# A change to a kernel

A Trainium2 kernel in raw Bass. Each change is traced through the code before it is run; then its result is given, and at the end why.

## The inputs

The reference program's inputs, by name, type and shape:

~~~text
x: float32 [12500, 128]
src: int32 [212500]
dst: int32 [212500]
edge_type_9: int32 [212500]
L0_gnn_W_msg: float32 [128, 128]
L0_gnn_b_msg: float32 [128]
L0_gnn_W_ih: float32 [384, 128]
L0_gnn_W_hh: float32 [384, 128]
L0_gnn_b_ih: float32 [384]
L0_gnn_b_hh: float32 [384]
L1_gnn_W_msg: float32 [128, 128]
L1_gnn_b_msg: float32 [128]
L1_gnn_edge_embed: float32 [9, 128]
L1_gnn_W_ih: float32 [384, 128]
L1_gnn_W_hh: float32 [384, 128]
L1_gnn_b_ih: float32 [384]
L1_gnn_b_hh: float32 [384]
~~~

## The kernel

This version passes the check below. Parts that the changes do not touch are left out, as marked.

~~~python
from contextlib import ExitStack
import concourse.bass as bass
from concourse import mybir
ALU = mybir.AluOpType
ACT = mybir.ActivationFunctionType
AX = mybir.AxisListType
F32 = mybir.dt.float32
F16 = mybir.dt.float16
F8 = mybir.dt.float8e4
I32 = mybir.dt.int32
U32 = mybir.dt.uint32
NODES = 12500
EDGES = 212500
H = 128
TYPES = 9
TC = 12
NT = 125
NTILES = NODES // NT
WT = 4
WN = NT * WT
WINDOWS = NODES // WN
EC = 125
CHUNKS = EDGES // EC
STEPS = 5
EPS = 1e-5
FAR = 1 << 20
def general_path(nc, x, src, dst, etype, W0, W1, b0, b1, bm0, bm1, emb, out):
    with ExitStack() as ctx:
        def sb(name, shape, dt=F32):
            return ctx.enter_context(nc.sbuf_tensor(name, shape, dt))
        def psum(name, shape, dt=F32):
            return ctx.enter_context(nc.psum_tensor(name, shape, dt))
        def sem(name):
            return ctx.enter_context(nc.semaphore(name))
        rows = nc.dram_tensor("state", [NODES, H], F32, kind="Internal").ap()
        sums = nc.dram_tensor("edge_sums", [NODES, H + TC], F32, kind="Internal").ap()
# ... lines 37 to 65 left out
        agg = sb("agg", [H, WN])
        r_g = sb("r_g", [H, WN])
        z_g = sb("z_g", [H, WN])
        n_g = sb("n_g", [H, WN])
        t_g = sb("t_g", [H, WN])
        d_g = sb("d_g", [H, WN])
# ... lines 72 to 79 left out
        banks = [psum(f"bank{i}", [128, 512]) for i in range(8)]
# ... lines 81 to 84 left out
        def w_ih(layer, gate):
            return w_sb[:, layer, H * (1 + gate):H * (2 + gate)]
        def w_hh(layer, gate):
            return w_sb[:, layer, H * (4 + gate):H * (5 + gate)]
# ... lines 89 to 105 left out
            def _(pool):
                pool.memset(emb_sb[:, :, :], 0.0).then_inc(emb_zero, 1)
                pool.iota(iota_i[:, :], [[1, 128]], base=0, channel_multiplier=-1).then_inc(consts, 1)
# ... lines 109 to 128 left out
            def _(pool):
                pool.iota(iota_i[0:EC, 0:TC], [[1, TC]], base=0, channel_multiplier=0).then_inc(iota_ready, 1)
            @block.vector
            def _(dve):
                dve.wait_ge(iota_ready, 1)
                dve.tensor_copy(iota_t[:, :], iota_i[0:EC, 0:TC]).then_inc(vc, 1)
                dve.wait_ge(vc, 8)
        def take(eng, sem, n=1):
            eng.wait_ge(sem, n)
            eng.sem_inc(sem, -n)
# ... lines 139 to 146 left out
                def _(sp):
                    by_tile = sums.rearrange("(a p) f -> a p f", p=NT)
                    with sp.Fori(0, NTILES // 4) as a:
                        for t in range(4):
                            sp.dma_start(by_tile[a * 4 + t], zeros[:, :]).then_inc(zeroed, 16)
                        take(sp, zeroed, 64)
                    sp.sem_inc(sums_clear, 1)
# ... lines 154 to 198 left out
                def _(pe):
                    with pe.Fori(0, CHUNKS):
                        take(pe, idx_pe)
                        pe.transpose(banks[0][0:EC, 0:EC], out_f[:, 0:1].to_broadcast([EC, EC]), ident[0:EC, 0:EC]).then_inc(bcast, 1)
                        take(pe, same_ready)
                        pe.matmul(banks[1][0:EC, 0:H + TC], same[:, :], msg[:, :], start=True, stop=True).then_inc(sel_done, 1)
# ... lines 205 to 308 left out
P = 128
# ... lines 310 to 317 left out
JOB_COLS = -(-BLOCKS // P)
EXTRA = JOB_COLS
JC = JOB_COLS + 1
WJ = NTILES + WT
TILE = 512
class Fast:
    pass
def take(eng, sem, n=1):
    eng.wait_ge(sem, n)
    eng.sem_inc(sem, -n)
def find_jobs(nc, f, src, dst, etype):
    with ExitStack() as ctx:
        def sb(name, shape, dt=F32):
            return ctx.enter_context(nc.sbuf_tensor(name, shape, dt))
        def sem(name):
            return ctx.enter_context(nc.semaphore(name))
        banks = [ctx.enter_context(nc.psum_tensor(f"sort_bank{i}", [P, 512], F32)) for i in range(8)]
        bufs = [sb("keys_a", [P, COLS]), sb("keys_b", [P, COLS])]
        making = ExitStack()
        def made(name, dt=F32):
            return making.enter_context(nc.sbuf_tensor(name, [EC, CHUNKS], dt))
# ... lines 339 to 342 left out
        raw = [made(n, I32) for n in ("raw_from", "raw_to", "raw_kind")]
        fl = [made(f"fl{i}") for i in range(8)]
        integer, low = made("integer", I32), made("low", I32)
        keys_d = nc.dram_tensor("sorted_keys", [ROWS + 1, P], F32, kind="Internal").ap()
        firsts_d = nc.dram_tensor("first_keys", [ROWS], F32, kind="Internal").ap()
        edges_in, own, sign_ready = sem("edges_in"), sem("own"), sem("sign_ready")
        to_pe, on_psum, off_psum = sem("to_pe"), sem("on_psum"), sem("off_psum")
        own_n = 0
        key_u = bufs[0][:, :].bitcast(U32)
        with nc.Block() as block:
            @block.sync
            def _(sp):
                for t, d in zip(raw, (dst, src, etype)):
                    sp.dma_start(t[:, :], d).then_inc(edges_in, 16)
                sp.wait_ge(edges_in, 48)
            @block.gpsimd
# ... lines 359 to 364 stand in the diff
                def step(ins):
                    nonlocal n
                    n += 1
                    ins.then_inc(own, 1)
                    dve.wait_ge(own, n)
                def floor_div(out, x, d):
                    step(dve.tensor_scalar(fl[6][:, :], x, 0.5, 1.0 / d, ALU.add, ALU.mult))
# ... lines 372 to 374 left out
                    step(dve.tensor_tensor(out, out, fl[7][:, :], ALU.subtract))
                frm, to, kind, tile, window, tmp = (t[:, :] for t in fl[0:6])
# ... lines 377 to 404 left out
        NAT = COLS.bit_length() - 1
# ... lines 406 to 408 left out
        def pairs(buf, j, cols=slice(0, COLS)):
# ... lines 410 to 475 left out
            def _(pe):
                for turn, cur in enumerate(sources()):
                    for b in range(4):
                        pe.wait_ge(to_pe, turn * 4 + b + 1)
                        for i in range(4 * b, 4 * b + 4):
                            ins = pe.transpose(banks[b][:, (i % 4) * P:(i % 4 + 1) * P], bufs[cur][:, i * P:(i + 1) * P], f.ident[:, :])
                        ins.then_inc(on_psum, 1)
            @block.scalar
            def _(act):
                for turn, cur in enumerate(sources()):
                    for b in range(4):
                        act.wait_ge(on_psum, turn * 4 + b + 1)
                        act.copy(bufs[1 - cur][:, b * BANK:(b + 1) * BANK], banks[b][:, :]).then_inc(off_psum, 1)
# ... lines 489 to 498 left out
def cut_jobs(nc, f, sem, sb, banks):
# ... lines 500 to 516 left out
    sums = sb("sums", [P, 2])
    bad = sb("bad", [1, 2])
    stored, firsts_in, shifted_in = sem("stored_keys"), sem("firsts_in"), sem("shifted_in")
    iota_in, rows_ready, rows_in, rows2_in = sem("iota_in"), sem("rows_ready"), sem("rows_in"), sem("rows2_in")
    own, fields, turned, moved, total = sem("own2"), sem("fields"), sem("turned2"), sem("moved"), sem("total")
    field_used = sem("field_used")
    n_pads = KEYS - EDGES
    with nc.Block() as block:
# ... lines 525 to 622 left out
        def _(pe):
            m = 0
            for i in range(3):
                pe.wait_ge(fields, i + 1)
                for c0 in range(0, JC, 4):
                    if m >= 7:
                        pe.wait_ge(moved, m - 6)
                    for c in range(c0, min(c0 + 4, JC)):
                        ins = pe.transpose(banks[m % 7][:, (c - c0) * P:(c - c0 + 1) * P], field[:, c, :], f.ident[:, :])
                    ins.then_inc(turned, 1)
                    m += 1
            pe.matmul(banks[7][0:1, 0:2], f.ones[:, 0:1], sums[:, :], start=True, stop=True).then_inc(total, 1)
        @block.scalar
        def _(act):
            m = 0
            for i, out in enumerate((f.job_from, f.job_to, f.job_kind)):
                for c0 in range(0, JC, 4):
                    width = (min(c0 + 4, JC) - c0) * P
                    act.wait_ge(turned, m + 1)
                    act.activation(out[:, c0 * P:c0 * P + width], banks[m % 7][:, 0:width], ACT.Copy,
                                   bias=-1.0 if i == 0 else 0.0).then_inc(moved, 1)
                    m += 1
                    if m % -(-JC // 4) == 0:
                        act.wait_ge(moved, m)
                        act.sem_inc(field_used, 1)
GROUP = WT
GROUPS = NTILES // GROUP
LOAD = 10
LOADS = NTILES // LOAD
# ... lines 652 to 762 stand in the diff
def network(nc, f, x, xT, out):
    with ExitStack() as ctx:
        def sb(name, shape, dt=F32):
# ... lines 766 to 775 stand in the diff
        res, rows = sb("res_win", [NT, WT, H]), sb("rows_win", [NT, WT, H])
        stats, mv = sb("stats_win", [NT, WT, 6]), sb("mv_win", [NT, WT, 2])
        var, std, rstd = (sb(n + "_win", [NT, WT]) for n in ("var", "std", "rstd"))
        (h_in, res_in, sums_done, high_out, agg_ready, gates_done, rz_ready, pre_n, n_ready, new_ready, back_done,
         var_ready, std_ready, rows_ready, yT_done, yT_ready, msg_done, msg_ready, high_ready, rest_ready, state_out,
         rows_out, own) = (sem(n) for n in
            ("h_in", "res_in", "sums_done", "high_out", "agg_ready", "gates_done", "rz_ready", "pre_n", "n_ready", "new_ready",
             "back_done", "var_ready", "std_ready", "rows_ready", "yT_done", "yT_ready", "msg_done", "msg_ready", "high_ready",
             "rest_ready", "state_out", "rows_out", "own"))
        load_free = [sem(f"load_free{i}") for i in range(SLOTS)]
        load_in = [sem(f"load_in{i}") for i in range(SLOTS)]
        state_d = nc.dram_tensor("state_T", [H, NODES], F32, kind="Internal").ap()
        rows_d = nc.dram_tensor("normed_rows", [NODES, H], F32, kind="Internal").ap()
        def window(a, w):
            return a[:, bass.ds(w * WN, WN)]
        def pe_messages(pe, Lm, of):
            for t in range(WT):
                ins = pe.matmul(msg_ps[0:NT, t * H:(t + 1) * H], of[:, t * NT:(t + 1) * NT], f.w[:, Lm, 0:H], start=True, stop=True)
            ins.then_inc(msg_done, 1)
        def by_tile(ps):
            return ps[0:NT, :].rearrange("p (t f) -> p t f", t=WT)
        def dve_messages(dve, Lm, to, w):
            take(dve, msg_done)
            dve.drain()
            dve.tensor_tensor(msg[:, :, :], by_tile(msg_ps), f.b_msg[0:NT, Lm, :].unsqueeze(1).to_broadcast([NT, WT, H]), ALU.add).then_inc(msg_ready, 1)
            take(dve, high_ready)
            dve.tensor_tensor(rest[:, :, :], msg[:, :, :], to[0:NT, bass.ds(w * WT, WT), 0, :], ALU.subtract).then_inc(rest_ready, 1)
        def act_messages(act, to, w, then=None):
            take(act, msg_ready)
            act.copy(to[0:NT, bass.ds(w * WT, WT), 0, :], msg[:, :, :]).then_inc(high_ready, 1)
            if then:
# ... lines 807 to 837 stand in the diff
                ins = pe.transpose(bank[0:NT, t * H:(t + 1) * H], new[:, t * NT:(t + 1) * NT], f.ident[:, :])
            ins.then_inc(back_done, 1)
        def dve_moments(dve, bank):
            take(dve, back_done)
            take(dve, res_in, 16)
            dve.tensor_tensor(msg[:, :, :], res[:, :, :], by_tile(bank), ALU.add).then_inc(own, 1)
            take(dve, own)
            for t in range(WT):
                last = dve.bn_stats(stats[:, t, :], msg[:, t, :])
            last.then_inc(own, 1)
            take(dve, own)
            for t in range(WT):
                last = dve.bn_aggr(mv[:, t, :], stats[:, t, :])
            last.then_inc(own, 1)
            take(dve, own)
            dve.tensor_scalar(var[:, :], mv[:, :, 1], EPS, None, ALU.add).then_inc(var_ready, 1)
        def dve_normed(dve):
            take(dve, std_ready)
            dve.reciprocal(rstd[:, :], std[:, :]).then_inc(own, 1)
            take(dve, own)
            for t in range(WT):
                last = dve.tensor_scalar(rows[:, t, :], msg[:, t, :], mv[:, t, 0:1], rstd[:, t:t + 1], ALU.subtract, ALU.mult)
            last.then_inc(rows_ready, 1)
# ... lines 861 to 863 left out
        def act_sums(act, parity):
            take(act, sums_done)
            act.copy(high[:, :], sums_ps[parity][0][:, 0:WN]).then_inc(high_out, 1)
        def dve_sums(dve, parity):
            take(dve, high_out)
            dve.scalar_tensor_tensor(out=agg[:, :], in0=sums_ps[parity][1][:, 0:WN], scalar=1.0 / LOW, in1=high[:, :],
                                     op0=ALU.mult, op1=ALU.add).then_inc(agg_ready, 1)
        def first_messages():
            with nc.Block() as block:
                @block.sync
                def _(sp):
                    sp.dma_start(state_d, xT).then_inc(state_out, 16)
                    with sp.Fori(0, WINDOWS) as w:
                        take(sp, state_free)
                        sp.dma_start(h[:, :], window(xT, w)).then_inc(h_in, 16)
                @block.tensor
                def _(pe):
                    with pe.Fori(0, WINDOWS):
                        take(pe, h_in, 16)
                        pe_messages(pe, 0, h)
                @block.vector
                def _(dve):
                    dve.sem_inc(state_free, 1)
                    with dve.Fori(0, WINDOWS) as w:
                        dve_messages(dve, 0, msgs[0], w)
                        dve.sem_inc(state_free, 1)
                @block.scalar
                def _(act):
                    with act.Fori(0, WINDOWS) as w:
                        act_messages(act, msgs[0], w)
            with nc.Block() as block:
                @block.sync
                def _(sp):
                    take(sp, state_free)
                    take(sp, state_out, 16)
        state_free = sem("state_free")
        def advance(now, after_it, norm):
            Lm = 1 if norm else 0
            with nc.Block() as block:
                @block.sync
                def _(sp):
                    with sp.Fori(0, WINDOWS) as w:
                        for g in range(LOADS):
                            take(sp, load_free[g % SLOTS])
                            sp.dma_start(loads[g % SLOTS][:, :], f.tiles_d[w][:, g * LOAD * WORDS:(g + 1) * LOAD * WORDS]).then_inc(load_in[g % SLOTS], 16)
                    for free in load_free:
                        take(sp, free)
# ... lines 911 to 951 left out
                def _(act):
                    def load_state(w):
                        act.dma_start(h[:, :], window(state_d, w)).then_inc(h_in, 16)
                        if norm:
                            act.dma_start(res[:, :, :], windows_of(x)[w]).then_inc(res_in, 16)
                    def post(w, last=False):
                        def move():
                            act.dma_start(window(state_d, w), new[:, :]).then_inc(state_out, 16)
                            if norm:
                                act.dma_start(windows_of(rows_d)[w], rows[:, :, :]).then_inc(rows_out, 16)
                            if not last:
                                load_state(w + 1)
# ... lines 964 to 976 left out
                def _(dve):
                    def post(w):
                        dve.drain()
                        dve_gates(dve, 0)
                        if norm:
                            dve_moments(dve, gates_ps[2])
                            dve_normed(dve)
                            take(dve, yT_done)
                            dve.tensor_copy(new[:, :], turn_ps[:, 0:WN]).then_inc(yT_ready, 1)
                        dve_messages(dve, Lm, msgs[after_it], w)
                        take(dve, state_out, 16)
                        if norm:
                            take(dve, rows_out, 16)
                    dve_sums(dve, 0)
                    with dve.Fori(0, WINDOWS // 2) as pair:
                        post(pair * 2)
                        dve_sums(dve, 1)
# ... lines 994 to 1009 stand in the diff
        kind_sums, kindT = sb("kind_sums", [NT, GROUP, TC]), sb("kindT", [TC, WN])
        agg_msgs = sb("agg_msgs", [H, WN])
        tile_done, tile_out = [sem("tile_done_act"), sem("tile_done_dve")], [sem("tile_out_act"), sem("tile_out_dve")]
        ident_ready = sem("ident_ready")
        kinds_ready, kindT_done, kindT_ready, embed_done, agg_full = (
            sem(n) for n in ("kinds_ready", "kindT_done", "kindT_ready", "embed_done", "agg_full"))
        turn, (high_ps, low_ps) = banks[2:4], sums_ps[0]
        L = 1
        with nc.Block() as block:
            @block.sync
            def _(sp):
                by_node = f.tiles_d.rearrange("w p c -> p w c")
# ... lines 1022 to 1028 stand in the diff
            @block.tensor
            def _(pe):
                def transpose_tile(k):
                    w, a = divmod(k, WT)
                    if k % (PART * WT) == 0:
                        take(pe, load_in[w // PART], 16)
                    if k >= 2:
                        take(pe, tile_out[k % 2])
                    for g in range(GROUP):
                        counts = strips[w // PART][0:NT, w % PART, g, :].bitcast(F8)[:, a * NT:(a + 1) * NT]
                        ins = pe.matmul(turn[k % 2][0:NT, g * NT:(g + 1) * NT], counts, ident16[:, :], start=True, stop=True)
                    ins.then_inc(tile_done[k % 2], 1)
                def products(k):
                    for half, ps in enumerate((high_ps, low_ps)):
                        ins = pe.matmul(ps[:, 0:WN], msgs[1][0:NT, k, half, :], turned[k % 4][:, :], start=k == 0, stop=k == NTILES - 1)
                    return ins
                def after(k):
                    if k == KINDS_TURN:
                        take(pe, kinds_ready)
                        for g in range(GROUP):
                            ins = pe.transpose(gates_ps[0][0:TC, g * NT:(g + 1) * NT], kind_sums[:, g, :], f.ident[0:NT, 0:NT])
                        ins.then_inc(kindT_done, 1)
                    if k == EMBED:
                        take(pe, kindT_ready)
                        pe.matmul(gates_ps[1][:, 0:WN], f.emb[:, :], kindT[:, :], start=True, stop=True).then_inc(embed_done, 1)
# ... lines 1054 to 1058 left out
                def window_sums(first):
# ... lines 1060 to 1079 left out
            def _(act):
                def load_state(v):
                    act.dma_start(h[:, :], window(state_d, v)).then_inc(h_in, 16)
                    act.dma_start(res[:, :, :], windows_of(rows_d)[v]).then_inc(res_in, 16)
                def after(k, v, last=False):
# ... lines 1085 to 1088 left out
                    if k == GATES + 10:
                        take(act, pre_n)
                        act.activation(n_g[:, :], t_g[:, :], ACT.Tanh, bias=f.b[:, L, 3:4]).then_inc(n_ready, 1)
# ... lines 1092 to 1098 left out
                def tiles(v=None):
                    for k in range(0, NTILES, 2):
                        take(act, tile_done[0])
                        act.copy(turned[k % 4][:, :], turn[0][0:NT, 0:WN]).then_inc(tile_out[0], 1)
                        if v is not None:
                            after(k, v)
                    act_sums(act, 0)
                load_state(0)
                tiles()
                with act.Fori(1, WINDOWS) as v:
                    tiles(v - 1)
                for k in range(0, NTILES, 2):
                    after(k, WINDOWS - 1, True)
            @block.vector
            def _(dve):
                def after(k):
                    if k == KINDS_TURN + 3:
                        take(dve, kindT_done)
                        dve.tensor_copy(kindT[:, :], gates_ps[0][0:TC, 0:WN]).then_inc(kindT_ready, 1)
                    if k == EMBED + 3:
                        take(dve, embed_done)
# ... lines 1120 to 1136 stand in the diff
                        dve_normed(dve)
                def sum_kinds():
                    dve.drain()
                    dve.tensor_reduce(kind_sums[:, :, :], kinds[:, :, :, :].rearrange("p w g t -> p g t w"), AX.X, ALU.add).then_inc(kinds_ready, 1)
                def tiles(post):
                    if post:
                        sum_kinds()
                    for k in range(1, NTILES, 2):
                        take(dve, tile_done[1])
                        dve.tensor_copy(turned[k % 4][:, :], turn[1][0:NT, 0:WN]).then_inc(tile_out[1], 1)
                        if (k + 1) % (PART * WT) == 0:
                            i = k // (PART * WT)
                            dve.drain()
                            dve.tensor_copy(kinds[:, i * PART:(i + 1) * PART, :, :],
                                            strips[i][0:NT, :, :, :].bitcast(F8)[:, :, :, WN:TILE]).then_inc(load_free[i], 1)
# ... lines 1152 to 1156 left out
                    dve.scalar_tensor_tensor(out=agg_msgs[:, :], in0=low_ps[:, 0:WN], scalar=1.0 / LOW, in1=high[:, :],
                                             op0=ALU.mult, op1=ALU.add).then_inc(agg_ready, 1)
                dve.tensor_copy(ident16[:, :], f.ident[0:NT, 0:NT]).then_inc(ident_ready, 1)
                for free in load_free:
                    dve.sem_inc(free, 1)
# ... lines 1162 to 1168 left out
def gnn_kernel(nc, x, xT, src, dst, etype, W0, W1, b0, b1, bm0, bm1, emb, out):
    with ExitStack() as ctx:
        f = Fast()
        def sb(name, shape, dt=F32):
            return ctx.enter_context(nc.sbuf_tensor(name, shape, dt))
        def sem(name):
            return ctx.enter_context(nc.semaphore(name))
        f.ident, f.zeros, f.ones = sb("f_ident", [P, P]), sb("f_zeros", [1, P]), sb("f_ones", [P, 1])
        f.general = sb("general", [1, 1], I32)
        f.tiles_d = nc.dram_tensor("adjacency", [WINDOWS, P, NTILES * WORDS], U32, kind="Internal").ap()
        f.w, f.b = sb("f_w", [H, 2, 7 * H]), sb("f_b", [H, 2, 7])
        f.b_msg, f.emb = sb("f_b_msg", [P, 2, H]), sb("f_emb", [TC, H])
        f.w_ih = lambda layer, gate: f.w[:, layer, H * (1 + gate):H * (2 + gate)]
        f.w_hh = lambda layer, gate: f.w[:, layer, H * (4 + gate):H * (5 + gate)]
        diff = sb("f_diff", [P, P], I32)
        diff_ready, zeroed, weights_in, made = sem("diff_ready"), sem("emb_zeroed"), sem("weights_in"), sem("made")
        with nc.Block() as block:
            @block.sync
            def _(sp):
                for i, (W, b, bm) in enumerate(((W0, b0, bm0), (W1, b1, bm1))):
                    sp.dma_start(f.w[:, i, :], W).then_inc(weights_in, 16)
                    sp.dma_start(f.b[:, i, :], b).then_inc(weights_in, 16)
                    sp.dma_start(f.b_msg[:, i, :], bm.to_broadcast([P, H])).then_inc(weights_in, 16)
# ... lines 1192 to 1195 left out
            def _(pool):
                pool.memset(f.emb[:, :], 0.0).then_inc(zeroed, 1)
                pool.iota(diff[:, :], [[1, P]], base=0, channel_multiplier=-1).then_inc(diff_ready, 1)
            @block.vector
            def _(dve):
                dve.memset(f.zeros[:, :], 0.0)
                dve.memset(f.ones[:, :], 1.0)
                dve.wait_ge(diff_ready, 1)
                dve.tensor_scalar(f.ident[:, :], diff[:, :], 0.0, None, ALU.is_equal).then_inc(made, 1)
# ... lines 1205 to 1220 stand in the diff
    import numpy as np
    import concourse.bacc as bacc
    from concourse import mybir
    from concourse.bass_utils import run_bass_kernel_spmd
    def weights(msg, ih, hh):
        return np.concatenate([np.asarray(a).T for a in (msg, ih, hh)], axis=1)
# ... lines 1227 to 1249 left out
~~~

## The check

Each version is built for the chip and then run in the instruction-level simulator with its race detector on. The run must end, and the outputs must be finite and agree with the reference within bounds. A version can fail by a data race, a semaphore race, a deadlock, NaN or inf, wrong values, a read of memory that it has not written, or a refusal by the build. The simulator fills memory that was never written with NaN and refuses most reads of bytes that still belong to an earlier tile.

## Change 1, to the kernel above

~~~diff
--- before.py
+++ after.py
@@ -359,6 +359,8 @@
             def _(pool):
                 pool.iota(lane[:, :], [[1, 1]], base=0, channel_multiplier=1).then_inc(sign_ready, 1)
                 pool.memset(bufs[0][:, :].bitcast(I32), PAD_CODE << CODE_SHIFT).then_inc(sign_ready, 1)
+                pool.wait_ge(sign_ready, 2)
+                pool.memset(f.msgs0[96:P, :, :, :], 0.0)
             @block.vector
             def _(dve):
                 n = 0
@@ -652,111 +654,6 @@
 SLOTS = 5
 BATCH = 8
 WORDS = TILE // 4
-def build(nc, f):
-    with ExitStack() as ctx:
-        def sb(name, shape, dt=F32):
-            return ctx.enter_context(nc.sbuf_tensor(name, shape, dt))
-        def sem(name):
-            return ctx.enter_context(nc.semaphore(name))
-        pair = [ctx.enter_context(nc.psum_tensor(f"tile_pair{i}", [P, 2, TILE], F32)) for i in range(2)]
-        col_i = sb("col_i", [P, TILE], I32)
-        col = sb("col", [P, TILE], F16)
-        col_b = sb("col_b", [P, P, BATCH], F16)
-        from_w, to_w, kind_w = (sb(n, [P, WJ], F16) for n in ("from_w", "to_w", "kind_w"))
-        to_f = sb("to_f", [P, WJ])
-        hot_from = [sb(f"hot_from{i}", [P, P, BATCH], F16) for i in range(3)]
-        hot_kind = [sb(f"hot_kind{i}", [P, BATCH, TC], F16) for i in range(3)]
-        hot_to = [sb(f"hot_to{i}", [P, WN], F16) for i in range(BATCH)]
-        strip = [sb(f"strip{i}", [P, GROUP * WORDS], U32) for i in range(SLOTS)]
-        iota_in, col_ready, own = sem("build_iota"), sem("col_ready"), sem("build_own")
-        hot_ready, hot_free = sem("hot_ready"), sem("hot_free")
-        pair_ready, pair_free = sem("pair_ready"), [sem("pair_free0"), sem("pair_free1")]
-        strip_ready, strip_free = sem("strip_ready"), sem("strip_free")
-        strip_out = [sem(f"strip_out{i}") for i in range(SLOTS)]
-        jobs = [(i, c) for i in range(WT) for c in (i, WT + i)] + [(i, WT + i) for i in range(WT, NTILES)]
-        batches = WJ // BATCH
-        ring = [b % 2 for b in range(batches - 1)] + [2]
-        with nc.Block() as block:
-            @block.gpsimd
-            def _(pool):
-                pool.iota(col_i[:, :], [[1, TILE]], base=0, channel_multiplier=0).then_inc(iota_in, 1)
-            @block.vector
-            def _(dve):
-                take(dve, iota_in)
-                dve.tensor_copy(col[:, :], col_i[:, :])
-                dve.tensor_copy(col_b[:, :, :], col_i[:, 0:P].unsqueeze(2).to_broadcast([P, P, BATCH])).then_inc(own, 1)
-                take(dve, own)
-                dve.sem_inc(hot_free, BATCH - 1)
-                with dve.Fori(0, WINDOWS) as w:
-                    dve.drain()
-                    for out, jobs_of in ((from_w, f.job_from), (kind_w, f.job_kind), (to_f, f.job_to)):
-                        dve.tensor_copy(out[:, 0:WT], jobs_of[:, bass.ds(w * WT + EXTRA * P, WT)])
-                        last = dve.tensor_copy(out[:, WT:WJ], jobs_of[:, bass.ds(w * NTILES, NTILES)])
-                    last.then_inc(own, 1)
-                    take(dve, own)
-                    for n, (_, c) in enumerate(jobs):
-                        b, i = divmod(n, BATCH)
-                        if i == 0:
-                            cols = slice(b * BATCH, (b + 1) * BATCH)
-                            dve.tensor_tensor(hot_from[ring[b]][:, :, :], col_b[:, :, :],
-                                              from_w[:, cols].unsqueeze(1).to_broadcast([P, P, BATCH]), ALU.is_equal)
-                            dve.tensor_tensor(hot_kind[ring[b]][:, :, :], col[:, 0:TC].unsqueeze(1).to_broadcast([P, BATCH, TC]),
-                                              kind_w[:, cols].unsqueeze(2).to_broadcast([P, BATCH, TC]), ALU.is_equal)
-                        take(dve, hot_free)
-                        dve.tensor_scalar(hot_to[i][:, :], col[:, 0:WN], to_f[:, c:c + 1], None, ALU.is_equal).then_inc(hot_ready, 1)
-                take(dve, hot_free, BATCH - 1)
-            @block.tensor
-            def _(pe):
-                with pe.Fori(0, WINDOWS):
-                    for n, (slot, c) in enumerate(jobs):
-                        b, i = divmod(c, BATCH)
-                        half = slot // 2 % 2
-                        out = pair[half][:, slot % 2, :]
-                        start = n == 0 or jobs[n - 1][0] != slot
-                        stop = n == WJ - 1 or jobs[n + 1][0] != slot
-                        if start and slot % 2 == 0:
-                            take(pe, pair_free[half])
-                        take(pe, hot_ready)
-                        lhs = hot_from[ring[b]][:, :, i]
-                        pe.matmul(out[:, WN:TILE], lhs, hot_kind[ring[b]][:, i, :], start=start, stop=stop,
-                                  skip_group_check=True).then_inc(hot_free, 1)
-                        ins = pe.matmul(out[:, 0:WN], lhs, hot_to[n % BATCH][:, :], start=False, stop=stop, skip_group_check=True)
-                        if stop and slot % 2 == 1:
-                            ins.then_inc(pair_ready, 1)
-            @block.scalar
-            def _(act):
-                act.sem_inc(pair_free[0], 1)
-                act.sem_inc(strip_free, SLOTS)
-                with act.Fori(0, WINDOWS):
-                    for g in range(GROUPS):
-                        take(act, strip_free)
-                        for half in range(2):
-                            take(act, pair_ready)
-                            words = strip[g % SLOTS][:, 2 * half * WORDS:2 * (half + 1) * WORDS]
-                            act.activation(words.bitcast(F8), pair[half][:, :, :].rearrange("p a b -> p (a b)"), ACT.Copy,
-                                           saturate=False).then_inc(strip_ready if half else pair_free[0], 1)
-                take(act, strip_free, SLOTS)
-            @block.sync
-            def _(sp):
-                sp.sem_inc(pair_free[1], 1)
-                with sp.Fori(0, WINDOWS) as w:
-                    def sent(g):
-                        take(sp, strip_out[g % SLOTS], 16)
-                        sp.sem_inc(strip_free, 1)
-                    for g in range(GROUPS):
-                        take(sp, strip_ready)
-                        sp.sem_inc(pair_free[1], 1)
-                        at = (w + g) % GROUPS * (GROUP * WORDS)
-                        sp.dma_start(f.tiles_d[w][:, bass.ds(at, GROUP * WORDS)], strip[g % SLOTS][:, :]).then_inc(strip_out[g % SLOTS], 16)
-                        if g >= SLOTS - 2:
-                            sent(g - SLOTS + 2)
-                    for g in range(GROUPS - SLOTS + 2, GROUPS):
-                        sent(g)
-        with nc.Block() as block:
-            @block.tensor
-            def _(pe):
-                take(pe, pair_free[0])
-                take(pe, pair_free[1])
 def windows_of(a):
     return a.rearrange("(w t p) f -> w p t f", t=WT, p=NT)
 LOW = 2048.0
@@ -766,10 +663,12 @@
             return ctx.enter_context(nc.sbuf_tensor(name, shape, dt))
         def sem(name):
             return ctx.enter_context(nc.semaphore("net_" + name))
-        banks = [ctx.enter_context(nc.psum_tensor(f"net_bank{i}", [P, TILE], F32)) for i in range(8)]
-        sums_ps, gates_ps = (banks[0:2], banks[2:4]), banks[4:8]
+        banks = [ctx.enter_context(nc.psum_tensor(f"net_bank{i}", [P, TILE], F32)) for i in range(4)]
+        pair = [ctx.enter_context(nc.psum_tensor(f"net_pair{i}", [P, 2, TILE], F32)) for i in range(2)]
+        halves = [[p[:, i, :] for i in range(2)] for p in pair]
+        sums_ps, gates_ps = (banks[0:2], halves[0]), banks[2:4] + halves[1]
         msg_ps, turn_ps = gates_ps[0], gates_ps[1]
-        msgs = [sb(f"messages{i}", [P, NTILES, 2, H], F16) for i in range(2)]
+        msgs = [f.msgs0, sb("messages1", [P, NTILES, 2, H], F16)]
         h, agg, high = sb("h_win", [H, WN]), sb("agg_win", [H, WN]), sb("high_win", [H, WN])
         r_g, z_g, n_g, t_g, d_g, new = (sb(n + "_win", [H, WN]) for n in ("r", "z", "n", "t", "d", "new"))
         msg, rest = sb("msg_win", [NT, WT, H]), sb("rest_win", [NT, WT, H])
@@ -807,31 +706,40 @@
                 then()
             take(act, rest_ready)
             act.activation(to[0:NT, bass.ds(w * WT, WT), 1, :], rest[:, :, :], ACT.Copy, scale=LOW)
-        def pe_gates(pe, L):
+        def pe_rz(pe, L):
             take(pe, h_in, 16)
             for g in range(2):
                 pe.matmul(gates_ps[g][:, 0:WN], f.w_ih(L, g), agg[:, :], start=True, stop=False)
-                pe.matmul(gates_ps[g][:, 0:WN], f.w_hh(L, g), h[:, :], start=False, stop=True)
-            pe.matmul(gates_ps[2][:, 0:WN], f.w_ih(L, 2), agg[:, :], start=True, stop=True)
-            pe.matmul(gates_ps[3][:, 0:WN], f.w_hh(L, 2), h[:, :], start=True, stop=True).then_inc(gates_done, 1)
+                ins = pe.matmul(gates_ps[g][:, 0:WN], f.w_hh(L, g), h[:, :], start=False, stop=True)
+            return ins
+        def pe_n(pe, L, ps_i, ps_h):
+            pe.matmul(ps_i[:, 0:WN], f.w_ih(L, 2), agg[:, :], start=True, stop=True)
+            return pe.matmul(ps_h[:, 0:WN], f.w_hh(L, 2), h[:, :], start=True, stop=True)
+        def pe_gates(pe, L):
+            pe_rz(pe, L)
+            pe_n(pe, L, *gates_ps[2:4]).then_inc(gates_done, 1)
         def act_gates(act, L):
             take(act, gates_done)
             act.activation(r_g[:, :], gates_ps[0][:, 0:WN], ACT.Sigmoid, bias=f.b[:, L, 1:2])
             act.activation(z_g[:, :], gates_ps[1][:, 0:WN], ACT.Sigmoid, bias=f.b[:, L, 2:3]).then_inc(rz_ready, 1)
             take(act, pre_n)
             act.activation(n_g[:, :], t_g[:, :], ACT.Tanh, bias=f.b[:, L, 3:4]).then_inc(n_ready, 1)
-        def dve_gates(dve, L):
-            take(dve, rz_ready)
-            dve.scalar_tensor_tensor(out=d_g[:, :], in0=gates_ps[3][:, 0:WN], scalar=f.b[:, L, 6:7], in1=r_g[:, :],
+        def dve_candidate(dve, L, ps_i, ps_h):
+            dve.scalar_tensor_tensor(out=d_g[:, :], in0=ps_h[:, 0:WN], scalar=f.b[:, L, 6:7], in1=r_g[:, :],
                                      op0=ALU.add, op1=ALU.mult).then_inc(own, 1)
             take(dve, own)
-            dve.tensor_tensor(t_g[:, :], d_g[:, :], gates_ps[2][:, 0:WN], ALU.add).then_inc(pre_n, 1)
+            dve.tensor_tensor(t_g[:, :], d_g[:, :], ps_i[:, 0:WN], ALU.add).then_inc(pre_n, 1)
+        def dve_new(dve):
             take(dve, n_ready)
             dve.tensor_tensor(d_g[:, :], h[:, :], n_g[:, :], ALU.subtract).then_inc(own, 1)
             take(dve, own)
             dve.tensor_tensor(t_g[:, :], d_g[:, :], z_g[:, :], ALU.mult).then_inc(own, 1)
             take(dve, own)
             dve.tensor_tensor(new[:, :], t_g[:, :], n_g[:, :], ALU.add).then_inc(new_ready, 1)
+        def dve_gates(dve, L):
+            take(dve, rz_ready)
+            dve_candidate(dve, L, *gates_ps[2:4])
+            dve_new(dve)
         def pe_back(pe, bank):
             take(pe, new_ready)
             for t in range(WT):
@@ -994,16 +902,213 @@
                         post(pair * 2 + 1)
                         dve_sums(dve, 0)
                     post(WINDOWS - 1)
+        def build_and_advance():
+            with ExitStack() as building:
+                def sb(name, shape, dt=F32):
+                    return building.enter_context(nc.sbuf_tensor(name, shape, dt))
+                col_i = sb("col_i", [P, TILE], I32)
+                col = sb("col", [P, TILE], F16)
+                col_b = sb("col_b", [P, P, BATCH], F16)
+                from_w, to_w, kind_w = (sb(n, [P, WJ], F16) for n in ("from_w", "to_w", "kind_w"))
+                to_f = sb("to_f", [P, WJ])
+                hot_from = [sb(f"hot_from{i}", [P, P, BATCH], F16) for i in range(3)]
+                hot_kind = [sb(f"hot_kind{i}", [P, BATCH, TC], F16) for i in range(3)]
+                hot_to = [sb(f"hot_to{i}", [P, WN], F16) for i in range(BATCH)]
+                strip = [sb(f"strip{i}", [P, GROUP * WORDS], U32) for i in range(SLOTS)]
+                group_msgs = [sb(f"group_msgs{i}", [P, GROUP, 2, H], F16) for i in range(SLOTS)]
+                (iota_in, b_own, hot_ready, hot_free, pair_ready, strip_ready, strip_free, strip_seen, summed, rz_done,
+                 rz_taken, n_done) = (sem(n) for n in (
+                    "iota_in", "b_own", "hot_ready", "hot_free", "pair_ready", "strip_ready", "strip_free", "strip_seen", "summed",
+                    "rz_done", "rz_taken", "n_done"))
+                pair_free = [sem("pair_free0"), sem("pair_free1")]
+                strip_out, group_in = ([sem(f"{n}{i}") for i in range(SLOTS)] for n in ("strip_out", "group_in"))
+                jobs = [(i, c) for i in range(WT) for c in (i, WT + i)] + [(i, WT + i) for i in range(WT, NTILES)]
+                batches = WJ // BATCH
+                ring = [b % 2 for b in range(batches - 1)] + [2]
+                BEHIND = 2
+                PE_RZ, PE_N, PE_MSG = 1, 5, 12
+                ACT_RZ, ACT_N, ACT_MSG = 2, 7, 13
+                DVE_RZ, DVE_N, DVE_NEW, DVE_MSG = 4, 7, 9, 15
+                with nc.Block() as block:
+                    @block.gpsimd
+                    def _(pool):
+                        pool.iota(col_i[:, :], [[1, TILE]], base=0, channel_multiplier=0).then_inc(iota_in, 1)
+                    @block.vector
+                    def _(dve):
+                        def window_jobs(w, post):
+                            dve.drain()
+                            for out, jobs_of in ((from_w, f.job_from), (kind_w, f.job_kind), (to_f, f.job_to)):
+                                dve.tensor_copy(out[:, 0:WT], jobs_of[:, bass.ds(w * WT + EXTRA * P, WT)])
+                                last = dve.tensor_copy(out[:, WT:WJ], jobs_of[:, bass.ds(w * NTILES, NTILES)])
+                            last.then_inc(b_own, 1)
+                            take(dve, b_own)
+                            for n, (slot, c) in enumerate(jobs):
+                                b, i = divmod(n, BATCH)
+                                if i == 0:
+                                    cols = slice(b * BATCH, (b + 1) * BATCH)
+                                    dve.tensor_tensor(hot_from[ring[b]][:, :, :], col_b[:, :, :],
+                                                      from_w[:, cols].unsqueeze(1).to_broadcast([P, P, BATCH]), ALU.is_equal)
+                                    dve.tensor_tensor(hot_kind[ring[b]][:, :, :], col[:, 0:TC].unsqueeze(1).to_broadcast([P, BATCH, TC]),
+                                                      kind_w[:, cols].unsqueeze(2).to_broadcast([P, BATCH, TC]), ALU.is_equal)
+                                take(dve, hot_free)
+                                dve.tensor_scalar(hot_to[i][:, :], col[:, 0:WN], to_f[:, c:c + 1], None, ALU.is_equal).then_inc(hot_ready, 1)
+                                if slot % GROUP == GROUP - 1 and (n == WJ - 1 or jobs[n + 1][0] != slot) and post:
+                                    after(slot // GROUP, w - 1)
+                        def after(g, w):
+                            if g == 0:
+                                dve_sums(dve, 0)
+                            if g == DVE_RZ:
+                                take(dve, rz_ready)
+                                dve.sem_inc(rz_taken, 1)
+                            if g == DVE_N:
+                                take(dve, n_done)
+                                dve_candidate(dve, 0, *gates_ps[0:2])
+                            if g == DVE_NEW:
+                                dve_new(dve)
+                            if g == DVE_MSG:
+                                dve_messages(dve, 0, msgs[1], w)
+                                take(dve, state_out, 16)
+                        take(dve, iota_in)
+                        dve.tensor_copy(col[:, :], col_i[:, :])
+                        dve.tensor_copy(col_b[:, :, :], col_i[:, 0:P].unsqueeze(2).to_broadcast([P, P, BATCH])).then_inc(b_own, 1)
+                        take(dve, b_own)
+                        dve.sem_inc(hot_free, BATCH - 1)
+                        window_jobs(0, False)
+                        with dve.Fori(1, WINDOWS) as w:
+                            window_jobs(w, True)
+                        take(dve, hot_free, BATCH - 1)
+                        for g in range(GROUPS):
+                            after(g, WINDOWS - 1)
+                    @block.tensor
+                    def _(pe):
+                        def tiles(g):
+                            for n, (slot, c) in enumerate(jobs):
+                                if slot // GROUP != g:
+                                    continue
+                                b, i = divmod(c, BATCH)
+                                half = slot // 2 % 2
+                                out = pair[half][:, slot % 2, :]
+                                start = n == 0 or jobs[n - 1][0] != slot
+                                stop = n == WJ - 1 or jobs[n + 1][0] != slot
+                                if start and slot % 2 == 0:
+                                    take(pe, pair_free[half])
+                                take(pe, hot_ready)
+                                lhs = hot_from[ring[b]][:, :, i]
+                                pe.matmul(out[:, WN:TILE], lhs, hot_kind[ring[b]][:, i, :], start=start, stop=stop,
+                                          skip_group_check=True).then_inc(hot_free, 1)
+                                ins = pe.matmul(out[:, 0:WN], lhs, hot_to[n % BATCH][:, :], start=False, stop=stop, skip_group_check=True)
+                                if stop and slot % 2 == 1:
+                                    ins.then_inc(pair_ready, 1)
+                        def sums(g):
+                            take(pe, strip_seen)
+                            take(pe, group_in[g % SLOTS], 16)
+                            for i in range(GROUP):
+                                counts = strip[g % SLOTS][0:NT, i * WORDS:(i + 1) * WORDS].bitcast(F8)[:, 0:WN]
+                                for half, ps in enumerate(sums_ps[0]):
+                                    ins = pe.matmul(ps[:, 0:WN], group_msgs[g % SLOTS][0:NT, i, half, :], counts,
+                                                    start=g == 0 and i == 0, stop=g == GROUPS - 1 and i == GROUP - 1)
+                            ins.then_inc(*((summed, 1) if g < GROUPS - 1 else (sums_done, 1)))
+                        def after(g):
+                            if g == 0:
+                                take(pe, agg_ready)
+                                pe.sem_inc(summed, 1)
+                            if g == PE_RZ:
+                                pe_rz(pe, 0).then_inc(rz_done, 1)
+                            if g == PE_N:
+                                take(pe, rz_taken)
+                                pe_n(pe, 0, *gates_ps[0:2]).then_inc(n_done, 1)
+                            if g == PE_MSG:
+                                take(pe, new_ready)
+                                pe_messages(pe, 0, new)
+                        def window_sums(post):
+                            for g in range(GROUPS):
+                                tiles(g)
+                                if post:
+                                    after(g)
+                                if g >= BEHIND:
+                                    sums(g - BEHIND)
+                            for g in range(GROUPS - BEHIND, GROUPS):
+                                sums(g)
+                        window_sums(False)
+                        with pe.Fori(1, WINDOWS):
+                            window_sums(True)
+                        for g in range(GROUPS):
+                            after(g)
+                    @block.scalar
+                    def _(act):
+                        def load_state(w):
+                            act.dma_start(h[:, :], window(state_d, w)).then_inc(h_in, 16)
+                        def after(g, w, last=False):
+                            def move():
+                                act.dma_start(window(state_d, w), new[:, :]).then_inc(state_out, 16)
+                                if not last:
+                                    load_state(w + 1)
+                            if g == ACT_RZ:
+                                take(act, rz_done)
+                                act.activation(r_g[:, :], gates_ps[0][:, 0:WN], ACT.Sigmoid, bias=f.b[:, 0, 1:2])
+                                act.activation(z_g[:, :], gates_ps[1][:, 0:WN], ACT.Sigmoid, bias=f.b[:, 0, 2:3]).then_inc(rz_ready, 1)
+                            if g == ACT_N:
+                                take(act, pre_n)
+                                act.activation(n_g[:, :], t_g[:, :], ACT.Tanh, bias=f.b[:, 0, 3:4]).then_inc(n_ready, 1)
+                            if g == ACT_MSG:
+                                act_messages(act, msgs[1], w, move)
+                        def window_strips(w):
+                            for g in range(GROUPS):
+                                take(act, strip_free)
+                                for half in range(2):
+                                    take(act, pair_ready)
+                                    words = strip[g % SLOTS][:, 2 * half * WORDS:2 * (half + 1) * WORDS]
+                                    act.activation(words.bitcast(F8), pair[half][:, :, :].rearrange("p a b -> p (a b)"), ACT.Copy,
+                                                   saturate=False).then_inc(strip_ready if half else pair_free[0], 1)
+                                if w is not None:
+                                    after(g, w)
+                            act_sums(act, 0)
+                        act.sem_inc(pair_free[0], 1)
+                        act.sem_inc(strip_free, SLOTS)
+                        load_state(0)
+                        window_strips(None)
+                        with act.Fori(1, WINDOWS) as w:
+                            window_strips(w - 1)
+                        for g in range(GROUPS):
+                            after(g, WINDOWS - 1, True)
+                        take(act, strip_free, SLOTS)
+                    @block.sync
+                    def _(sp):
+                        sp.sem_inc(pair_free[1], 1)
+                        with sp.Fori(0, WINDOWS) as w:
+                            def sent(g):
+                                take(sp, strip_out[g % SLOTS], 16)
+                                take(sp, summed)
+                                sp.sem_inc(strip_free, 1)
+                            for g in range(GROUPS):
+                                at = (w + g) % GROUPS * (GROUP * WORDS)
+                                sp.dma_start(group_msgs[g % SLOTS][:, :, :, :], msgs[0][:, bass.ds((w + g) % GROUPS * GROUP, GROUP), :, :]).then_inc(group_in[g % SLOTS], 16)
+                                take(sp, strip_ready)
+                                sp.sem_inc(pair_free[1], 1)
+                                sp.sem_inc(strip_seen, 1)
+                                sp.dma_start(f.tiles_d[w][:, bass.ds(at, GROUP * WORDS)], strip[g % SLOTS][:, :]).then_inc(strip_out[g % SLOTS], 16)
+                                if g >= SLOTS - 2:
+                                    sent(g - SLOTS + 2)
+                            for g in range(GROUPS - SLOTS + 2, GROUPS):
+                                sent(g)
+                with nc.Block() as block:
+                    @block.tensor
+                    def _(pe):
+                        take(pe, pair_free[0])
+                        take(pe, pair_free[1])
+        first_messages()
+        build_and_advance()
         with ExitStack() as ring:
             loads = [ring.enter_context(nc.sbuf_tensor(f"load{i}", [P, LOAD * WORDS], U32)) for i in range(SLOTS)]
-            first_messages()
-            with nc.Fori(0, STEPS // 2):
+            advance(1, 0, False)
+            with nc.Fori(0, STEPS // 2 - 1):
                 advance(0, 1, False)
                 advance(1, 0, False)
             advance(0, 1, True)
         PART = WINDOWS // SLOTS
         KINDS_TURN, EMBED, GATES, BACK, STORE = 6, 12, 18, 50, 84
-        strips = [sb(f"strips{i}", [P, PART, GROUP, WORDS], U32) for i in range(SLOTS)]
+        strips = [msgs[0][:, :, :, :].rearrange("p k t f -> p (k t f)").bitcast(U32)[:, i * PART * GROUP * WORDS:(i + 1) * PART * GROUP * WORDS]
+                  .rearrange("p (w g c) -> p w g c", w=PART, g=GROUP) for i in range(SLOTS)]
         turned = [sb(f"turned{i}", [NT, WN], F16) for i in range(4)]
         ident16 = sb("ident16", [NT, NT], F16)
         kinds = sb("kinds", [NT, WINDOWS, GROUP, TC])
@@ -1022,7 +1127,7 @@
                 with sp.Fori(0, WINDOWS) as v:
                     for i in range(SLOTS):
                         take(sp, load_free[i])
-                        sp.dma_start(strips[i][:, :, :, :].rearrange("p w g c -> p w (g c)"),
+                        sp.dma_start(strips[i].rearrange("p w g c -> p w (g c)"),
                                      by_node[:, i * PART:(i + 1) * PART, bass.ds(v * GROUP * WORDS, GROUP * WORDS)]).then_inc(load_in[i], 16)
                 for free in load_free:
                     take(sp, free)
@@ -1120,17 +1225,9 @@
                         dve.tensor_tensor(agg[:, :], agg_msgs[:, :], gates_ps[1][:, 0:WN], ALU.add).then_inc(agg_full, 1)
                     if k == GATES + 7:
                         take(dve, rz_ready)
-                        dve.scalar_tensor_tensor(out=d_g[:, :], in0=gates_ps[3][:, 0:WN], scalar=f.b[:, L, 6:7], in1=r_g[:, :],
-                                                 op0=ALU.add, op1=ALU.mult).then_inc(own, 1)
-                        take(dve, own)
-                        dve.tensor_tensor(t_g[:, :], d_g[:, :], gates_ps[2][:, 0:WN], ALU.add).then_inc(pre_n, 1)
+                        dve_candidate(dve, L, *gates_ps[2:4])
                     if k == GATES + 13:
-                        take(dve, n_ready)
-                        dve.tensor_tensor(d_g[:, :], h[:, :], n_g[:, :], ALU.subtract).then_inc(own, 1)
-                        take(dve, own)
-                        dve.tensor_tensor(t_g[:, :], d_g[:, :], z_g[:, :], ALU.mult).then_inc(own, 1)
-                        take(dve, own)
-                        dve.tensor_tensor(new[:, :], t_g[:, :], n_g[:, :], ALU.add).then_inc(new_ready, 1)
+                        dve_new(dve)
                     if k == BACK + 5:
                         dve_moments(dve, gates_ps[0])
                     if k == BACK + 21:
@@ -1205,16 +1302,13 @@
                 dve.wait_ge(weights_in, 112)
                 dve.tensor_tensor(f.b[:, :, 1:3], f.b[:, :, 1:3], f.b[:, :, 4:6], ALU.add).then_inc(made, 1)
                 dve.wait_ge(made, 2)
-        jobs = ExitStack()
-        f.job_from, f.job_to, f.job_kind = (jobs.enter_context(nc.sbuf_tensor(n, [P, JC * P], F16))
-                                            for n in ("job_from", "job_to", "job_kind"))
+        f.msgs0 = sb("messages0", [P, NTILES, 2, H], F16)
+        f.job_from, f.job_to, f.job_kind = (sb(n, [P, JC * P], F16) for n in ("job_from", "job_to", "job_kind"))
         find_jobs(nc, f, src, dst, etype)
         general = nc.values_load(f.general[0:1, 0:1])
         with nc.If(general != 0):
             general_path(nc, x, src, dst, etype, W0, W1, b0, b1, bm0, bm1, emb, out)
         with nc.Else():
-            build(nc, f)
-            jobs.close()
             network(nc, f, x, xT, out)
 def kernel(x, src, dst, edge_type_9, L0_gnn_W_msg, L0_gnn_b_msg, L0_gnn_W_ih, L0_gnn_W_hh, L0_gnn_b_ih, L0_gnn_b_hh,
            L1_gnn_W_msg, L1_gnn_b_msg, L1_gnn_edge_embed, L1_gnn_W_ih, L1_gnn_W_hh, L1_gnn_b_ih, L1_gnn_b_hh):
~~~

### Trace

1. The hunks in order.
- find_jobs: Pool waits `sign_ready` >= 2, then zeroes `f.msgs0[96:P]`.
- `build` is removed along with its PSUM pairs and semaphores.
- network head: PSUM becomes `banks` 0..3 plus two two-bank `pair` tensors. `sums_ps = (banks[0:2], halves[0])` and `gates_ps = banks[2:4] + halves[1]`. `msgs[0]` is now `f.msgs0`.
- Gate helpers are split into `pe_rz`, `pe_n`, `dve_candidate` and `dve_new`.
- `build_and_advance` is new: it builds strips and runs step one using strips, `group_msgs` and the pairs.
- The step loop is shortened, and `strips` become views of `msgs[0]`.
- The last stage calls the DVE helpers.
- `f.msgs0` and the job tables now live to the end.

2. Space during building, per partition. Outer: msgs0 100*2*128*2 = 51200; f.w 7168; f.b_msg 1024; ident, zeros, emb and diff 2048. The job tables depend on BLOCKS, which is not printed; with 2500 window-tile blocks JC is 21 and three tables take 16128. Network: messages1 51200, nine 2000-byte windows 18000, four 2048-byte windows 8192. Building: 2048+1024+2048+624+416+6144+576+8000+10240+10240 = 41360. The sum is near 197 KB against about 208 KiB, with about 16 KB left. In find_jobs thirteen 6800-byte arrays, two key buffers of about 8 KB and the outer part stay near 183 KB. The total for general_path cannot be formed.

3. Does the group DMA read unwritten bytes? It copies all 128 partitions of `msgs[0]`, while messages are written to `0:NT` = 0..124. Partitions 125..127 come from the new memset, which covers 96..127. Partitions 96..124 are rewritten in a later block by ACT. Pool may write SBUF, and 32 partitions from 96 is an ordinary range. The `sign_ready` wait is met by Pool's own two increments; DVE's use of it is left out.

4. Steps: the old order ran 2*(0->1, 1->0) and then 0->1, which is five. The new order is build 0->1, `advance(1, 0)`, one trip of (0->1, 1->0), then 0->1 with norm: five. The final messages are in `msgs[1]`, which `products` reads, so `msgs[0]` is free. Views: 25600 fp16 are 12800 words, and 5*5*4*128 = 12800. They fit exactly.

5. Can the strip ring deadlock or be overwritten? SP at g loads `group_msgs[g % 5]`; iteration g-1 called `sent(g-4)`, so the sums of g-5 are finished. At the last g, `sums(24)` increments `sums_done` instead of `summed`, and the missing `summed` comes from PE `after(0)` of the next window, behind `tiles(0)`. Those tiles need `pair_free[0]` from ACT and `pair_free[1]` from SP, both given for g = 24 before SP blocks in `sent(24)`. `agg_ready` then needs DVE `after(0)`, reached once group 0's masks are issued, and `high_out` from `act_sums`. This closes. In the tail, `after(0)` on PE supplies the last `summed`.

6. Is the message handshake circular? ACT blocks at g = 13 for `msg_ready`, which DVE gives at g = 15 after the mask of slot 63, job 67. With 7 initial credits, job 67 needs 61 finished PE jobs, through slot 56. PE can run `tiles(14)` (slots 56..59, jobs to 63), because ACT released `pair_free[0]` and SP `pair_free[1]` for group 13. DVE reaches 15, and `msg_done` comes from PE at 12. It closes with a small margin. Earlier pairs: `rz_done` at PE 1, ACT 2; `rz_ready` DVE 4; `rz_taken` PE 5; `n_done` DVE 7; `pre_n` ACT 7; `n_ready` DVE 9; `new_ready` PE 12. Each consumer trails its producer, or the producer can progress within the credits.

7. PSUM during building: tiles use `pair[0]` and `pair[1]`, sums use banks 0 and 1, gates and messages use banks 2 and 3. These are disjoint. `pe_n` overwrites the r and z banks only after `rz_taken`, which follows ACT's reads through `rz_ready`. `sums(0)` of the next window starts after PE took `agg_ready`. In `advance`, parity 1 is `halves[0]` and gates are banks 2, 3 and `halves[1]`. These are disjoint as well.

8. PSUM in the last stage. The line between the hunks is untouched: `turn, (high_ps, low_ps) = banks[2:4], sums_ps[0]`. Formerly `gates_ps` was `banks[4:8]` and `banks[2:4]` was `sums_ps[1]`, idle there. Does the new assignment keep turn and gates apart? Now `gates_ps[0]` is `banks[2]` and `gates_ps[1]` is `banks[3]`, hence `turn[0]` is `gates_ps[0]` and `turn[1]` is `gates_ps[1]`. No diff line moves `turn`.

9. Follow the trips. PE `transpose_tile(k)` writes `turn[k % 2][0:NT, ...]`, gated only by `take(pe, tile_out[k % 2])`. ACT copies even tiles from `turn[0][0:NT, 0:WN]`. In the posted window, `after(6)` on PE takes `kinds_ready` and transposes into `gates_ps[0][0:TC, ...]`, partitions 0..11 of the same bank. `kinds_ready` comes from DVE before its tile loop and does not order ACT's copy of the latest even tile, so PE writes bytes that ACT may be reading.

10. DVE at k = 9 takes `kindT_done` and reads `gates_ps[0][0:TC, 0:WN]`. PE takes `kindT_ready` only at k = 12. Tiles 8 and 10 go into the same bank before that, gated only by ACT's `tile_out[0]`. Tile 8 or 10 therefore overwrites the kind rows or meets DVE's read unordered. The exact look-ahead in `window_sums` is left out, but no look-ahead makes ACT's or DVE's release cover the other's access. The Trainium skill's PSUM page says two engines on one bank and quadrant at once collide, and asks for a semaphore guard by bank and quadrant; none exists here.

11. Later uses repeat it: the embed product at k = 12 writes `gates_ps[1]`, also `turn[1]`, which DVE is copying; DVE reads it at k = 15 while odd tiles keep landing. Values would be wrong too, but the unordered pair is met at the kind transpose. The new halves used as `gates_ps[2:4]` do not overlap anything there.

12. Ranking: the building stage, space and handshakes close as far as printed; the last stage aliases turn banks with gate banks. Forecast: the race detector reports an unordered PSUM access between PE and ACT or DVE on bank 2, ahead of any comparison of wrong values.

Verdict before the run: it fails with a data race (chance of passing: 4 in 100).

### Result

The version failed with a data race.

~~~text
PsumBankConflict: PSUM bank conflict (core 0): Activation READ(net_bank2) and the earlier PE WRITE(net_bank2) both use PSUM bank 2, partitions 0-31, and nothing orders them: the earlier instruction is PE instruction #32680 and engine Activation is only synchronized with PE instructions through #32674.
Prior Instruction I-11977 :  PE Matmult out=[dt.float32@net_bank2_set+375:[[512, 12], [1, 125]]] in=[dt.float32@f_ident_set:[[128, 125], [1, 125]], dt.float32@kind_sums_set+36:[[48, 125], [1, 12]]] start_tensor_calc=True stop_tensor_calc=True is_transpose=True tile_size=(128, 32) tile_position=(0, 0)  update:S[net_kindT_done]++1
Current Instruction I-12959 : ACT TensorCopy out=[dt.float16@turned2_set:[[500, 125], [1, 500]]] in=[dt.float32@net_bank2_set:[[512, 125], [1, 500]]]  update:S[net_tile_out_act]++1
~~~

## Trying a fix

Steps 8 and 9 found this. I-11977 is the fourth kind transpose (`g` = 3, column 375) into `gates_ps[0]`; I-12959 is ACT's copy from `turn[0]` into `turned[2]`. Both are `net_bank2`. `turn` needs two idle banks: `sums_ps[1]`, unused in this stage; this also separates `turn[1]` from `gates_ps[1]`.

~~~diff
--- before.py
+++ after.py
@@ -1119,5 +1119,5 @@
         kinds_ready, kindT_done, kindT_ready, embed_done, agg_full = (
             sem(n) for n in ("kinds_ready", "kindT_done", "kindT_ready", "embed_done", "agg_full"))
-        turn, (high_ps, low_ps) = banks[2:4], sums_ps[0]
+        turn, (high_ps, low_ps) = sums_ps[1], sums_ps[0]
         L = 1
         with nc.Block() as block:
~~~

In the last stage `turn` takes the two halves of `pair[0]`, `products` keeps banks 0 and 1, and the gates keep banks 2 and 3 and `pair[1]`: eight separate banks, as before the change, with no new space. `advance` used `pair[0]` in an earlier block. The halves are already sliced as matmul outputs there. The building stage evidently ran; the remaining risk is a fault in later windows or wrong values. Chance of passing: 90 in 100.

The patched version passed the check.

The passing run confirms that the aliasing was the fault and that nothing behind it fails the check; the patched version was not run on a chip. The patch cures the fault by separating the banks. It adds no wait and gives up no overlap and no part of the change. The forecast's "eight separate banks" matches the printed lines. No second place needs mending, since both turn banks move in the one patched line. That `sums_ps[1]` is idle in the last stage rests in part on left-out lines of that stage; the passing run bears it out.

## Why change 1 failed

Instructions of two engines that touch one PSUM bank in the same quadrant of 32 partitions need an order between them, even where their addresses differ. The message names such a pair, on bank 2, partitions 0-31; the bank aliasing comes from the code. Before the change `gates_ps` was `banks[4:8]`, so the literal `banks[2:4]` named idle banks. On a chip the fault is real: the PSUM page gives a collision error and wrong reads for simultaneous access, and even without simultaneity the bytes can be overwritten.

The trace in hindsight. The forecast was right. Step 8 decided it by finding the untouched `turn` line against the moved `gates_ps`; step 9 then named the pair reported. The result settles whether an unordered access exists on bank 2 despite the omitted body of `window_sums`. Step 10's tile 8 and 10 overwrites and step 11's bank 3 overlap are not named by the message; both follow from the same aliasing, and the patched version has neither. Step 2 rests on an unprinted `BLOCKS` for its table size, and step 3 leaves DVE's use of `sign_ready` open. Step 9's "gated only" leaves out the `load_in` wait in `transpose_tile` at every twentieth tile, which does not order the pair reported. The failing run had reached the last stage, so the handshakes of steps 5 and 6 did not deadlock in it, and the patched version passed with the same building code.

To carry over. When a change renumbers PSUM banks behind names such as `gates_ps` and `sums_ps`, resolve every remaining direct slice such as `banks[2:4]`, in unchanged lines too, to its physical bank, and check which semaphore orders the users that now share it.
